# A change to a kernel

A Trainium2 kernel in raw Bass for eight cores. Each change is traced through the code before it is run; then its result is given, and at the end why.

## The inputs

The reference program's inputs, by name, type and shape, before any split over the cores:

~~~text
dense_ctx: float32 [1024, 16]
ids: int32 [1024, 39]
tbl_0: float32 [1000, 32]
tbl_1: float32 [1250, 32]
tbl_2: float32 [1000, 32]
tbl_3: float32 [1250, 32]
tbl_4: float32 [1000, 32]
tbl_5: float32 [1250, 32]
tbl_6: float32 [12500, 32]
tbl_7: float32 [1000, 32]
tbl_8: float32 [12500, 32]
tbl_9: float32 [12500, 32]
tbl_10: float32 [12500, 32]
tbl_11: float32 [125000, 32]
tbl_12: float32 [1250, 32]
tbl_13: float32 [1000, 32]
tbl_14: float32 [12500, 32]
tbl_15: float32 [125000, 32]
tbl_16: float32 [1250, 32]
tbl_17: float32 [1250, 32]
tbl_18: float32 [125000, 32]
tbl_19: float32 [12500, 32]
tbl_20: float32 [125000, 32]
tbl_21: float32 [125000, 32]
tbl_22: float32 [12500, 32]
tbl_23: float32 [12500, 32]
tbl_24: float32 [1250, 32]
tbl_25: float32 [1000, 32]
tbl_26: float32 [125000, 32]
tbl_27: float32 [12500, 32]
tbl_28: float32 [12500, 32]
tbl_29: float32 [12500, 32]
tbl_30: float32 [1000, 32]
tbl_31: float32 [1250, 32]
tbl_32: float32 [1000, 32]
tbl_33: float32 [1000, 32]
tbl_34: float32 [12500, 32]
tbl_35: float32 [1250, 32]
tbl_36: float32 [12500, 32]
tbl_37: float32 [1250, 32]
tbl_38: float32 [12500, 32]
W_top1: float32 [208, 512]
b_top1: float32 [512]
W_top2: float32 [512, 256]
b_top2: float32 [256]
W_top3: float32 [256, 1]
L0_rec_W1: float32 [1521, 128]
L0_rec_W2: float32 [2496, 128]
~~~

## The kernel

This version passes the check below. Lines that stand in the diff are not repeated here, as marked.

~~~python
from contextlib import ExitStack
import numpy as np
import concourse.bass as bass
from concourse import mybir
# ... lines 5 to 10 stand in the diff
B = B_ALL // CORES
K1, K2 = 128, 128
H = K1 // 2
DENSE = 16
TOP1, TOP2 = 512, 256
P = 128
Q = P // D
R = 4
BLOCK = Q * R
NBLK = B // BLOCK
NB = R * P
A = P // BLOCK
GATHERS = -(-F // A)
FPAD = GATHERS * A
PARTS = 3
PF = PARTS * FPAD
GROUPS = 3
GF = GROUPS * F
SHIFTS = [4, 3]
# ... lines 30 to 70 stand in the diff
            return ctx.enter_context(nc.sbuf_tensor(name, shape, dt))
        def pb(name, shape):
            return ctx.enter_context(nc.psum_tensor(name, shape, F32))
        def sem(name):
            return ctx.enter_context(nc.semaphore(name))
        ids_raw = sb("ids_raw", [P, NBLK + 1, GATHERS], mybir.dt.int32)
        idx = sb("idx", [P, NBLK, GATHERS], mybir.dt.int32)
# ... lines 78 to 135 stand in the diff
        parts_ready = sem("parts_ready")
        xt_in_psum = sem("xt_in_psum")
# ... lines 138 to 146 stand in the diff
        h1_turned = sem("h1_turned")
        h1_ready = sem("h1_ready")
# ... lines 149 to 370 stand in the diff
        def _(pe):
# ... lines 372 to 499 stand in the diff
    nc = bacc.Bacc("TRN2", target_bir_lowering=False, num_devices=1)
    per_core = [{} for _ in range(CORES)]
    def give(name, a, split=False):
        whole = None if split else np.ascontiguousarray(a)
        for core, arrays in enumerate(per_core):
            arrays[name] = np.ascontiguousarray(a[core]) if split else whole
        a = per_core[0][name]
        return nc.dram_tensor(name, a.shape, mybir.dt.from_np(a.dtype), kind="ExternalInput").ap()
    tables = [np.asarray(inputs[f"tbl_{f}"]) for f in range(F)]
    fields = np.minimum(np.arange(FPAD), F - 1)
    ids = np.asarray(inputs["ids"])[:, fields].reshape(CORES, NBLK, Q, R, GATHERS, A)
    ids = ids.transpose(0, 2, 3, 5, 1, 4).reshape(CORES, P, NBLK, GATHERS)
    start = np.concatenate([[0], np.cumsum([len(t) for t in tables])]).astype(np.int32)[fields]
    start = np.tile(start.reshape(GATHERS, A).T, (BLOCK, 1))
    ids = np.concatenate([ids, np.broadcast_to(start[None, :, None], (CORES, P, 1, GATHERS))], axis=2)
    w1 = np.asarray(inputs["L0_rec_W1"]).reshape(F, F, K1)
    forward = np.zeros((GF, CHUNKS, H), w1.dtype)
    mirrored = np.zeros((GF, CHUNKS, H), w1.dtype)
    for p in range(RIGHTS):
        for s in range(SHIFTS[p]):
            i, j = pair_fields(p, s)
            forward[:, chunk(s, p)], mirrored[:, chunk(s, p)] = w1[i, j, 0:H], w1[j, i, 0:H]
    forward[(GROUPS - 1) * F:, chunk(0, RIGHTS - 1)] = 0
    mirrored[(GROUPS - 1) * F:, chunk(0, RIGHTS - 1)] = 0
    w2 = np.asarray(inputs["L0_rec_W2"]).reshape(F, H, K2)
    w2_rows = np.zeros((P, I2, K2), w2.dtype)
    for odd in range(2):
        steps = len(range(odd, F, 2))
        w2_rows[odd * H:(odd + 1) * H, :steps] = w2[odd::2].transpose(1, 0, 2)
    kept = np.zeros((2, P, KEPT_STEPS, K1 - H), w1.dtype)
    for at, n, i in kept_places():
        kept[0, at:at + i + 1, n] = w1[i, :i + 1, H:]
        kept[1, at:at + i, n] = w1[:i, i, H:]
    out = nc.dram_tensor("out", (B, 1), F32, kind="ExternalOutput").ap()
    dlrm_tower(
        nc, give("ids", ids, split=True), give("table", np.concatenate(tables)),
        give("one_hot", one_hot()), give("identity", np.eye(P, dtype=np.float32)),
        give("w1_pairs", forward), give("w1_mirrored", mirrored),
        give("w1_kept", kept[0]), give("w1_kept_mirrored", kept[1]), give("w2", w2_rows),
        give("w_top1", np.asarray(inputs["W_top1"])),
        give("b_top1", np.asarray(inputs["b_top1"]).reshape(M1, P).T),
        give("w_top2", np.asarray(inputs["W_top2"]).reshape(M1, P, TOP2).transpose(1, 0, 2)),
        give("b_top2", np.asarray(inputs["b_top2"]).reshape(M2, P).T),
        give("w_top3", np.asarray(inputs["W_top3"]).reshape(M2, P).T),
        give("dense_t", np.asarray(inputs["dense_ctx"]).reshape(CORES, B, DENSE).transpose(0, 2, 1), split=True), out)
    results = run_bass_kernel_spmd(nc, per_core, core_ids=list(range(CORES))).results
    return np.concatenate([results[core]["out"] for core in range(CORES)], axis=0)
~~~

## The check

Each version is built for the chip and then run in the instruction-level simulator with its race detector on. The run must end, and the outputs must be finite and agree with the reference within bounds. A version can fail by a data race, a semaphore race, a deadlock, NaN or inf, wrong values, a read of memory that it has not written, or a refusal by the build. The simulator fills memory that was never written with NaN and refuses most reads of bytes that still belong to an earlier tile.

## Change 1, to the kernel above

~~~diff
--- before.py
+++ after.py
@@ -5,6 +5,7 @@
 from concourse.alu_op_type import AluOpType as ALU
 F32 = mybir.dt.float32
 BF16 = mybir.dt.bfloat16
+U16 = mybir.dt.uint16
 ACT = mybir.ActivationFunctionType
 CORES = 8
 B_ALL, F, D = 1024, 39, 32
@@ -30,41 +31,43 @@
 RIGHTS = len(SHIFTS)
 LEFTS = max(SHIFTS)
 CHUNKS = sum(SHIFTS)
-SHIFT_ROWS = 120
 HALF = NB // 2
 QF = Q * F
 GRAM = H + F
-DIAGS = 3
 RUNS = 2
 RRUN = R // RUNS
 I2 = -(-F // 2)
-LOW = D
-LOW_STEPS = LOW // 4
-HIGH_STEPS = -(-(F - LOW) // 2)
-KEPT_STEPS = LOW_STEPS + HIGH_STEPS
-KEPT_WAIT = 7
+KEPT_STEPS = I2
 M1, M2 = TOP1 // P, TOP2 // P
-EARLY = 2
 PIECES = [(0, GATHERS - 1), (GATHERS - 1, GATHERS)]
+UNITS = [(0, 1), (2, 3), (4, 5), (6,), (7,)]
+LEFT_BANKS = 3
+PROD_SLOTS = 4
+DIAGS = 4
+LEAD = 2
+ONE = 0x3F80
+def unit_of(n):
+    return next(u for u, blocks in enumerate(UNITS) if n in blocks)
 def partners(s):
     return sum(s < n for n in SHIFTS)
 def chunk(s, p):
     return sum(partners(t) for t in range(s)) + p
+def shift_of(c):
+    return next(s for s in range(LEFTS) if c < chunk(s, partners(s)))
 def pair_fields(p, s):
     g, i = np.divmod(np.arange(GF), F)
     return (i + s) % F, (i + CHUNKS * g + sum(SHIFTS[:p + 1]) - 1) % F
 def kept_places():
-    low = [(LOW * (i % 4), i // 4, i) for i in range(LOW)]
-    high = [(H * ((i - LOW) % 2), LOW_STEPS + (i - LOW) // 2, i) for i in range(LOW, F)]
-    return low + high
+    return [(H * (i % 2), i // 2, i) for i in range(F)]
 def one_hot():
-    out = np.zeros((PF, 1 + RIGHTS, P), np.float32)
-    arrays = [np.arange(P) % F] + [pair_fields(p, 0)[1] for p in range(RIGHTS)]
+    out = np.zeros((P, LEFTS + RIGHTS + 1, P), np.uint16)
+    arrays = [pair_fields(0, s)[0] for s in range(LEFTS)] + [pair_fields(p, 0)[1] for p in range(RIGHTS)]
     for n, field in enumerate(arrays):
         for part in range(PARTS):
-            out[part * FPAD + field, n, np.arange(len(field))] = 1.0
+            out[part * FPAD + field, n, np.arange(GF)] = ONE
+    out[np.arange(P), LEFTS + RIGHTS, np.arange(P)] = ONE
     return out
-def dlrm_tower(nc, ids, table, one_hot_sel, identity, w1_pairs, w1_mirrored, w1_kept, w1_kept_mirrored,
+def dlrm_tower(nc, ids, table, one_hot_bits, identity, w1_pairs, w1_mirrored, w1_kept, w1_kept_mirrored,
                w2, w_top1, b_top1, w_top2, b_top2, w_top3, dense_t, out):
     with ExitStack() as ctx:
         def sb(name, shape, dt=F32):
@@ -78,58 +81,64 @@
         rows = sb("rows", [P, NBLK, GATHERS, D])
         xh = sb("xh", [P, NBLK, R, H + PF])
         xt = sb("xt", [PF, 2, NB], BF16)
-        left = sb("left", [P, 2, LEFTS, NB])
-        prod = sb("prod", [GF, 2, CHUNKS, NB])
-        h1t = sb("h1t", [P, 2, HALF])
+        right = sb("right", [P, 2, RIGHTS, NB])
+        prod = sb("prod", [GF, PROD_SLOTS, CHUNKS, NB])
+        h1t = sb("h1t", [P, 2, NB])
         xdiag = sb("xdiag", [P, DIAGS, R, Q, F])
         gh = sb("gh", [P, I2, NBLK, Q, R])
         gx = sb("gx", [P, KEPT_STEPS, NBLK, Q, R])
-        sel = sb("sel", [PF, 1 + RIGHTS, P], BF16)
+        bits = sb("bits", [P, LEFTS + RIGHTS + 1, P], U16)
         ident = sb("ident", [P, P])
-        ident_b = sb("ident_b", [P, P], BF16)
         w1s = sb("w1s", [GF, CHUNKS, H])
+        w1a = sb("w1a", [GF, CHUNKS, H])
+        w1b = sb("w1b", [GF, CHUNKS, H])
         w2s = sb("w2s", [P, I2, K2])
         w1k = sb("w1k", [P, KEPT_STEPS, K1 - H])
         w1k_a = sb("w1k_a", [P, KEPT_STEPS, K1 - H])
         w1k_b = sb("w1k_b", [P, KEPT_STEPS, K1 - H])
-        wt1a = sb("wt1a", [K2, TOP1])
-        wt1b = sb("wt1b", [H + DENSE, TOP1])
+        wt1_2 = sb("wt1_2", [K2, TOP1])
+        wt1_1 = sb("wt1_1", [P, TOP1])
+        wt1_d = sb("wt1_d", [DENSE, TOP1])
         wt2 = sb("wt2", [P, M1, TOP2])
         wt3 = sb("wt3", [P, M2])
         bt1 = sb("bt1", [P, M1])
         bt2 = sb("bt2", [P, M2])
-        z2 = sb("z2", [K2, B])
-        z1 = sb("z1", [H + DENSE, B])
+        dense = sb("dense", [DENSE, B])
+        z = sb("z", [P, 2, B])
         t1 = sb("t1", [P, M1, B])
         t2 = sb("t2", [P, M2, B])
         y = sb("y", [1, B])
-        sel_raw = sb("sel_raw", [PF, 1 + RIGHTS, P])
-        w1a = sb("w1a", [GF, CHUNKS, H])
-        w1b = sb("w1b", [GF, CHUNKS, H])
-        ps_right = pb("ps_right", [P, 2, RIGHTS, NB])
-        ps_main = pb("ps_main", [P, 2, NB])
-        ps_left = pb("ps_left", [P, NB])
+        ps_left = pb("ps_left", [P, LEFT_BANKS, NB])
+        ps_turn = pb("ps_turn", [P, NB])
+        ps_main = pb("ps_main", [P, NB])
+        ps_h1 = pb("ps_h1", [P, NB])
         ps_gram = pb("ps_gram", [P, NB])
-        ps_xt = ps_left[:].bitcast(BF16)[0:PF, 0:NB]
+        ps_z = pb("ps_z", [P, NB])
+        ps_xt = ps_turn[:].bitcast(BF16)[0:PF, 0:NB]
         high = xh[:].bitcast(BF16)[:, :, :, 2 * H + 1::2]
-        banks = ps_right[:].rearrange("p s r n -> p (s r) n")
-        NBANKS = 2 * RIGHTS
-        gram_banks = [ps_left, ps_gram]
-        def gram_of(k):
-            src = gram_banks[k][:, 0:RRUN * QF].rearrange("j (r q i) -> j i q r", r=RRUN, q=Q)
-            return src, slice(k * RRUN, (k + 1) * RRUN)
+        picks = bits[:].bitcast(BF16)
+        ident_b = picks[:, LEFTS + RIGHTS, :]
+        z2_at, z1_at = slice(0, B), slice(B, 2 * B)
+        top1_bank = [ps_left[:, m, 0:B] for m in range(LEFT_BANKS)] + [ps_main[:, 0:B]]
+        top2_bank = [ps_turn[:, 0:B], ps_gram[:, 0:B]]
+        def gram_bank(v):
+            return ps_gram if v % 2 == 0 else ps_h1
+        def gram_of(v):
+            src = gram_bank(v)[:, 0:RRUN * QF].rearrange("j (r q i) -> j i q r", r=RRUN, q=Q)
+            n, k = divmod(v, RUNS)
+            return src, n, slice(k * RRUN, (k + 1) * RRUN)
         ids_in = sem("ids_in")
-        consts_in = sem("consts_in")
+        bits_in = sem("bits_in")
+        w1_in = sem("w1_in")
+        ident_in = sem("ident_in")
         weights_in = sem("weights_in")
         idx_ready = sem("idx_ready")
         gathered = [[sem(f"gathered{n}_{piece}") for piece in range(len(PIECES))] for n in range(NBLK)]
         out_done = sem("out_done")
         diag_zeroed = sem("diag_zeroed")
-        sel_ready = sem("sel_ready")
-        ident_ready = sem("ident_ready")
+        gx_zeroed = sem("gx_zeroed")
         w1_added = sem("w1_added")
         w1_ready = sem("w1_ready")
-        gx_zeroed = sem("gx_zeroed")
         w1k_ready = sem("w1k_ready")
         x_turned = sem("x_turned")
         rest_ready = sem("rest_ready")
@@ -138,9 +147,8 @@
         xt_ready = sem("xt_ready")
         diag_ready = sem("diag_ready")
         left_in_psum = sem("left_in_psum")
-        left_ready = sem("left_ready")
-        shifted = [[sem(f"shifted{n}_{s}") for s in range(LEFTS)] for n in range(2)]
         right_in_psum = sem("right_in_psum")
+        right_ready = sem("right_ready")
         prod_ready = sem("prod_ready")
         prod_used = sem("prod_used")
         h1t_ready = sem("h1t_ready")
@@ -149,222 +157,235 @@
         gram_full = sem("gram_full")
         gh_ready = sem("gh_ready")
         gx_ready = sem("gx_ready")
-        bank_full = sem("bank_full")
-        bank_read = sem("bank_read")
+        z_full = sem("z_full")
+        z2_ready = sem("z2_ready")
+        z1_ready = sem("z1_ready")
+        top_full = sem("top_full")
+        by_act = sem("by_act")
+        by_dve = sem("by_dve")
+        y_ready = sem("y_ready")
         block = ctx.enter_context(nc.Block())
-        order = ([("sum2",), ("kept",)] + [("top1", m) for m in range(M1)] + [("top2", m) for m in range(M2)]
-                 + [("top3", 0)])
-        use = {what: n for n, what in enumerate(order)}
-        bank = {what: banks[:, n % NBANKS] for what, n in use.items()}
-        bank["kept",] = ps_main[:, NBLK % 2]
-        fourth = [slice(n * I2 // 4, (n + 1) * I2 // 4) for n in range(4)]
-        weights = [(w2s[:, fourth[0]], w2[:, fourth[0]]), (bt1[:], b_top1),
-                   (w2s[:, fourth[1]], w2[:, fourth[1]]), (bt2[:], b_top2),
-                   (w2s[:, fourth[2]], w2[:, fourth[2]]), (wt3[:], w_top3),
-                   (w2s[:, fourth[3]], w2[:, fourth[3]]), (z1[H:], dense_t),
-                   (w1k_a[:], w1_kept), (wt1b[0:H], w_top1[0:H]),
-                   (w1k_b[:], w1_kept_mirrored), (wt1b[H:], w_top1[H + K2:]),
-                   (wt1a[:], w_top1[H:H + K2]), (wt2[:], w_top2)]
-        PER_BLOCK = 2
+        weights = [(w2s[:], w2), (w1k_a[:], w1_kept), (w1k_b[:], w1_kept_mirrored),
+                   (wt2[:], w_top2), (wt1_2[:], w_top1[H:H + K2]),
+                   (wt1_1[0:H], w_top1[0:H]), (wt1_1[H:], w_top1[0:H]), (wt1_d[:], w_top1[H + K2:]),
+                   (dense[:], dense_t), (bt1[:], b_top1), (bt2[:], b_top2), (wt3[:], w_top3)]
+        W_ALL = 16 * len(weights)
+        PER_BLOCK = 3
         @block.sync
         def _(sp):
             sp.dma_start(ids_raw[:], ids).then_inc(ids_in, 16)
-            for dst, src in ((ident[:], identity), (sel_raw[:], one_hot_sel), (w1a[:], w1_pairs),
-                             (w1b[:], w1_mirrored)):
-                sp.dma_start(dst, src).then_inc(consts_in, 16)
-            for n in range(NBLK):
-                sp.wait_ge(left_ready, n + 1)
-                if n >= 2:
-                    sp.wait_ge(prod_ready, LEFTS * (n - 1))
-                for s in range(1, LEFTS):
-                    sp.dma_start(left[0:SHIFT_ROWS, n % 2, s], left[s:s + SHIFT_ROWS, n % 2, 0])\
-                      .then_inc(shifted[n % 2][s], 16)
+            sp.dma_start(bits[:], one_hot_bits).then_inc(bits_in, 16)
+            sp.dma_start(w1a[:], w1_pairs).then_inc(w1_in, 16)
+            sp.dma_start(w1b[:], w1_mirrored).then_inc(w1_in, 16)
+            sp.dma_start(ident[:], identity).then_inc(ident_in, 16)
+            for n in range(-(-len(weights) // PER_BLOCK)):
+                sp.wait_ge(prod_ready, LEFTS * (n + 1))
                 for dst, src in weights[PER_BLOCK * n:PER_BLOCK * (n + 1)]:
                     sp.dma_start(dst, src).then_inc(weights_in, 16)
         @block.gpsimd
         def _(pool):
+            def gather(n, g):
+                piece = next(k for k, (first, end) in enumerate(PIECES) if first <= g < end)
+                nc.gpsimd.indirect_dma_start(
+                    rows[:, n, g, :], None, table,
+                    bass.IndirectOffsetOnAxis(ap=idx[:, n, g:g + 1], axis=0)).then_inc(gathered[n][piece], 16)
+            def pace(n, g):
+                p = LEFTS * (n - LEAD)
+                if g == 2:
+                    pool.wait_ge(parts_ready, len(PIECES) * (n - LEAD + 2))
+                else:
+                    pool.wait_ge(prod_ready, p + (g if g > 2 else g + 1))
             pool.wait_ge(idx_ready, 1)
             for n in range(NBLK):
-                for piece, (first, end) in enumerate(PIECES):
-                    for g in range(first, end):
-                        nc.gpsimd.indirect_dma_start(
-                            rows[:, n, g, :], None, table,
-                            bass.IndirectOffsetOnAxis(ap=idx[:, n, g:g + 1], axis=0)).then_inc(gathered[n][piece], 16)
+                for g in range(GATHERS):
+                    if n >= LEAD:
+                        pace(n, g)
+                    gather(n, g)
         @block.vector
         def _(dve):
             dve.wait_ge(ids_in, 16)
             nc.vector.tensor_tensor(idx[:], ids_raw[:, 0:NBLK], ids_raw[:, NBLK:].broadcast_to([P, NBLK, GATHERS]),
                                     ALU.add).then_inc(idx_ready, 1)
+            nc.vector.memset(gx[D:H], 0.0).then_inc(gx_zeroed, 1)
             nc.vector.memset(xdiag[:], 0.0).then_inc(diag_zeroed, 1)
-            nc.vector.memset(gx[D:H, LOW_STEPS:], 0.0).then_inc(gx_zeroed, 1)
-            dve.wait_ge(consts_in, 64)
+            dve.wait_ge(w1_in, 32)
             nc.vector.tensor_tensor(w1s[:], w1a[:], w1b[:], ALU.add).then_inc(w1_added, 1)
             dve.wait_ge(w1_added, 1)
             same = chunk(SHIFTS[0] - 1, 0)
             nc.vector.tensor_copy(w1s[0:F, same, :], w1a[0:F, same, :]).then_inc(w1_ready, 1)
-            def x_part(n, part, piece):
+            def x_part(part, piece):
                 first, end = PIECES[piece]
                 return slice(H + part * FPAD + first * A, H + part * FPAD + end * A)
             def high_half(n, part, piece):
-                at = x_part(n, part, piece)
+                at = x_part(part, piece)
                 return high[:, n, :, at.start - H:at.stop - H]
             def turn(n, piece):
                 first, end = PIECES[piece]
                 dve.wait_ge(gathered[n][piece], 16 * (end - first))
-                nc.vector.transpose(xh[:, n, :, x_part(n, 0, piece)].rearrange("p r (g a) -> p g r a", a=A),
+                nc.vector.transpose(xh[:, n, :, x_part(0, piece)].rearrange("p r (g a) -> p g r a", a=A),
                                     rows[:, n, first:end].rearrange("p g (r a) -> p g r a", a=A)).then_inc(x_turned, 1)
             def split_once(n, piece):
                 dve.wait_ge(x_turned, len(PIECES) * n + piece + 1)
-                nc.vector.tensor_tensor(xh[:, n, :, x_part(n, 1, piece)], xh[:, n, :, x_part(n, 0, piece)],
+                nc.vector.tensor_tensor(xh[:, n, :, x_part(1, piece)], xh[:, n, :, x_part(0, piece)],
                                         high_half(n, 0, piece), ALU.subtract).then_inc(rest_ready, 1)
             def split_twice(n, piece):
                 dve.wait_ge(rest_ready, len(PIECES) * n + piece + 1)
-                nc.vector.tensor_tensor(xh[:, n, :, x_part(n, 2, piece)], xh[:, n, :, x_part(n, 1, piece)],
+                nc.vector.tensor_tensor(xh[:, n, :, x_part(2, piece)], xh[:, n, :, x_part(1, piece)],
                                         high_half(n, 1, piece), ALU.subtract).then_inc(parts_ready, 1)
             def bring(n):
-                pieces = range(len(PIECES))
-                if n == 0:
-                    for piece in pieces:
-                        turn(n, piece)
-                        split_once(n, piece)
-                        split_twice(n, piece)
-                else:
-                    for piece in pieces:
-                        turn(n, piece)
-                    for piece in pieces:
-                        split_once(n, piece)
-                    for piece in pieces:
-                        split_twice(n, piece)
+                for piece in range(len(PIECES)):
+                    turn(n, piece)
+                    split_once(n, piece)
+                    split_twice(n, piece)
             def products(n, s):
+                dve.wait_ge(left_in_psum, LEFTS * n + s + 1)
                 if s == 0:
-                    dve.wait_ge(left_ready, n + 1)
-                    dve.wait_ge(right_in_psum, n + 1)
-                else:
-                    dve.wait_ge(shifted[n % 2][s], 16 * (n // 2 + 1))
-                if n >= 2:
-                    dve.wait_ge(prod_used, LEFTS * (n - 2) + s + 1)
+                    dve.wait_ge(right_ready, RIGHTS * (n + 1))
+                if n >= PROD_SLOTS:
+                    dve.wait_ge(prod_used, LEFTS * unit_of(n - PROD_SLOTS) + s + 1)
                 ps = partners(s)
-                nc.vector.tensor_tensor(prod[:, n % 2, chunk(s, 0):chunk(s, ps), :], ps_right[0:GF, n % 2, 0:ps, :],
-                                        left[0:GF, n % 2, s].unsqueeze(1).broadcast_to([GF, ps, NB]),
-                                        ALU.mult).then_inc(prod_ready, 1)
-            for n in range(-1, NBLK):
-                if 0 <= n:
-                    products(n, 0)
+                left = ps_left[0:GF, (LEFTS * n + s) % LEFT_BANKS]
+                nc.vector.tensor_tensor(prod[:, n % PROD_SLOTS, chunk(s, 0):chunk(s, ps), :],
+                                        left.unsqueeze(1).broadcast_to([GF, ps, NB]),
+                                        right[0:GF, n % 2, 0:ps, :], ALU.mult).then_inc(prod_ready, 1)
+            def move_gx(v):
+                dve.wait_ge(gram_full, v + 1)
+                src, n, r = gram_of(v)
+                for odd in range(2):
+                    steps = len(range(odd, F, 2))
+                    last = nc.vector.tensor_copy(gx[odd * H:odd * H + F, 0:steps, n, :, r], src[H:GRAM, odd::2])
+                last.then_inc(gx_ready, 1)
+            bring(0)
+            for n in range(NBLK):
+                products(n, 0)
+                products(n, 1)
                 if n + 1 < NBLK:
                     bring(n + 1)
-                if 0 <= n:
-                    for s in range(1, LEFTS):
-                        products(n, s)
-            dve.wait_ge(weights_in, 16 * len(weights))
-            nc.vector.tensor_tensor(w1k[:], w1k_a[:], w1k_b[:], ALU.add).then_inc(w1k_ready, 1)
-            for n, k in [(n, k) for n in (NBLK - 2, NBLK - 1) for k in range(RUNS)]:
-                dve.wait_ge(gram_full, RUNS * n + k + 1)
-                dve.wait_ge(gx_ready, RUNS * n + k)
-                src, r = gram_of(k)
-                for a in range(4):
-                    nc.vector.tensor_copy(gx[a * LOW:(a + 1) * LOW, 0:LOW_STEPS, n, :, r], src[H:H + LOW, a:LOW:4])
-                for odd in range(2):
-                    steps = len(range(LOW + odd, F, 2))
-                    last = nc.vector.tensor_copy(gx[odd * H:odd * H + F, LOW_STEPS:LOW_STEPS + steps, n, :, r],
-                                                 src[H:GRAM, LOW + odd::2])
-                last.then_inc(gx_ready, 1)
+                products(n, 2)
+                products(n, 3)
+                if n == NBLK - 2:
+                    dve.wait_ge(weights_in, W_ALL)
+                    nc.vector.tensor_tensor(w1k[:], w1k_a[:], w1k_b[:], ALU.add).then_inc(w1k_ready, 1)
+            move_gx(RUNS * (NBLK - 1))
+            move_gx(RUNS * (NBLK - 1) + 1)
+            dve.wait_ge(z_full, 1)
+            nc.vector.tensor_copy(z[:, 1, :], ps_z[:, z1_at]).then_inc(z1_ready, 1)
+            for full, dst, src, bias in ((2, t1[:, 1], top1_bank[1], bt1[:, 1:2]),
+                                         (4, t1[:, 3], top1_bank[3], bt1[:, 3:4]),
+                                         (6, t2[:, 1], top2_bank[1], bt2[:, 1:2])):
+                dve.wait_ge(top_full, full)
+                nc.vector.tensor_scalar(dst, src, bias, 0.0, op0=ALU.add, op1=ALU.max).then_inc(by_dve, 1)
         @block.scalar
         def _(act):
-            act.wait_ge(consts_in, 64)
-            nc.scalar.copy(ident_b[:], ident[:]).then_inc(ident_ready, 1)
-            nc.scalar.copy(sel[:], sel_raw[:]).then_inc(sel_ready, 1)
             def move_xt(n):
                 act.wait_ge(xt_in_psum, n + 1)
                 if n >= 2:
-                    act.wait_ge(right_in_psum, n - 1)
+                    act.wait_ge(left_in_psum, LEFTS * (n - 1))
                 nc.scalar.copy(xt[:, n % 2], ps_xt).then_inc(xt_ready, 1)
-            def move_left(n):
-                act.wait_ge(left_in_psum, n + 1)
+            def move_right(n, p):
+                act.wait_ge(right_in_psum, RIGHTS * n + p + 1)
                 if n >= 2:
-                    act.wait_ge(prod_ready, LEFTS * (n - 2) + 1)
-                    for s in range(1, LEFTS):
-                        act.wait_ge(shifted[n % 2][s], 16 * (n // 2))
-                nc.scalar.copy(left[:, n % 2, 0], ps_left[:]).then_inc(left_ready, 1)
+                    act.wait_ge(prod_ready, LEFTS * (n - 1))
+                nc.scalar.copy(right[:, n % 2, p], ps_turn[:]).then_inc(right_ready, 1)
+            def move_h1t(u):
+                act.wait_ge(prod_used, LEFTS * (u + 1))
+                if u >= 2:
+                    act.wait_ge(h1_turned, u - 1)
+                cols = slice(0, HALF * len(UNITS[u]))
+                nc.scalar.copy(h1t[:, u % 2, cols], ps_main[:, cols]).then_inc(h1t_ready, 1)
+            def move_h1(u):
+                act.wait_ge(h1_turned, u + 1)
+                first = UNITS[u][0]
+                if len(UNITS[u]) == 2:
+                    dst = xh[:, first:first + 2, :, 0:H]
+                    src = ps_h1[:].rearrange("p (r n k) -> p n r k", r=R, n=2)
+                else:
+                    dst = xh[:, first, :, 0:H].rearrange("p (b r) k -> p r b k", b=2)
+                    src = ps_h1[:, 0:HALF].rearrange("p (r b k) -> p r b k", r=R // 2, b=2)
+                nc.scalar.copy(dst, src).then_inc(h1_ready, 1)
+            def move_gh(v):
+                act.wait_ge(gram_full, v + 1)
+                src, n, r = gram_of(v)
+                for odd in range(2):
+                    steps = len(range(odd, F, 2))
+                    last = nc.scalar.copy(gh[odd * H:(odd + 1) * H, 0:steps, n, :, r], src[0:H, odd::2])
+                last.then_inc(gh_ready, 1)
+            def move_gx(v):
+                if v == 0:
+                    act.wait_ge(gx_zeroed, 1)
+                src, n, r = gram_of(v)
+                for odd in range(2):
+                    steps = len(range(odd, F, 2))
+                    last = nc.scalar.copy(gx[odd * H:odd * H + F, 0:steps, n, :, r], src[H:GRAM, odd::2])
+                last.then_inc(gx_ready, 1)
             def make_diag(n):
+                if n == 0:
+                    act.wait_ge(diag_zeroed, 1)
                 if n >= DIAGS:
                     act.wait_ge(gram_full, RUNS * (n - DIAGS + 1))
-                if n == 0:
-                    act.wait_ge(diag_zeroed, 1)
                 act.wait_ge(x_turned, len(PIECES) * (n + 1))
                 for q in range(Q):
                     at = slice(q * D, (q + 1) * D)
                     done = nc.scalar.copy(xdiag[at, n % DIAGS, :, q, :], xh[at, n, :, H:GRAM])
                 done.then_inc(diag_ready, 1)
-            def move_h1t(n):
-                act.wait_ge(prod_used, LEFTS * (n + 1))
-                if n >= 2:
-                    act.wait_ge(h1_turned, n - 1)
-                nc.scalar.copy(h1t[:, n % 2, :], ps_main[:, n % 2, 0:HALF]).then_inc(h1t_ready, 1)
-            def move_h1(n):
-                act.wait_ge(h1_turned, n + 1)
-                dst = xh[:, n, :, 0:H].rearrange("p (b r) k -> p r b k", b=2)
-                nc.scalar.copy(dst, ps_main[:, n % 2, HALF:NB].rearrange("p (r b k) -> p r b k", r=R // 2, b=2))\
-                  .then_inc(h1_ready, 1)
-            def move_gh(n, k):
-                act.wait_ge(gram_full, RUNS * n + k + 1)
-                src, r = gram_of(k)
-                for odd in range(2):
-                    steps = len(range(odd, F, 2))
-                    last = nc.scalar.copy(gh[odd * H:(odd + 1) * H, 0:steps, n, :, r], src[0:H, odd::2])
-                last.then_inc(gh_ready, 1)
-            def move_gx(n, k):
-                if n == 0 and k == 0:
-                    act.wait_ge(gx_zeroed, 1)
-                act.wait_ge(gram_full, RUNS * n + k + 1)
-                src, r = gram_of(k)
-                for a in range(4):
-                    nc.scalar.copy(gx[a * LOW:(a + 1) * LOW, 0:LOW_STEPS, n, :, r], src[H:H + LOW, a:LOW:4])
-                for odd in range(2):
-                    steps = len(range(LOW + odd, F, 2))
-                    last = nc.scalar.copy(gx[odd * H:odd * H + F, LOW_STEPS:LOW_STEPS + steps, n, :, r],
-                                          src[H:GRAM, LOW + odd::2])
-                last.then_inc(gx_ready, 1)
-            for n in range(-1, NBLK + 1):
-                gram_now = 0 <= n - 1
-                feed = n + 1 < NBLK
-                if gram_now:
-                    move_h1t(n - 1)
-                if feed:
+            def move_gram(n, k):
+                move_gh(RUNS * n + k)
+                move_gx(RUNS * n + k)
+            move_xt(0)
+            move_right(0, 0)
+            move_right(0, 1)
+            make_diag(0)
+            for n in range(NBLK - 2):
+                u = unit_of(n) - 1
+                if n % 2 == 0:
+                    if u >= 0:
+                        move_h1t(u)
                     move_xt(n + 1)
-                if n == NBLK:
-                    move_gh(n - 2, 0)
-                if 0 <= n - 2:
-                    move_gh(n - 2, 1)
-                if 0 <= n - 2 and n < NBLK:
-                    move_gx(n - 2, 1)
-                if feed:
-                    move_left(n + 1)
-                if gram_now:
-                    move_h1(n - 1)
-                if feed:
+                    if u >= 0:
+                        move_h1(u)
+                    move_right(n + 1, 0)
+                    if u >= 0:
+                        move_gram(n - 2, 0)
+                    move_right(n + 1, 1)
                     make_diag(n + 1)
-                if gram_now and n != NBLK - 1:
-                    move_gh(n - 1, 0)
-                if gram_now and n < NBLK - 1:
-                    move_gx(n - 1, 0)
-            move_gh(NBLK - 1, 1)
-            act.wait_ge(bank_full, use["sum2",] + 1)
-            nc.scalar.copy(z2[:], bank["sum2",][:, 0:B]).then_inc(bank_read, 1)
-            act.wait_ge(bank_full, use["kept",] + 1)
-            for half in range(2):
-                last = nc.scalar.copy(z1[0:K1 - H, half * B // 2:(half + 1) * B // 2],
-                                      bank["kept",][half * H:(half + 1) * H, 0:B // 2])
-            last.then_inc(bank_read, 1)
-            act.wait_ge(weights_in, 16 * len(weights))
-            for stage, count, dst, bias in (("top1", M1, t1, bt1), ("top2", M2, t2, bt2)):
-                for m in range(count):
-                    act.wait_ge(bank_full, use[stage, m] + 1)
-                    nc.scalar.activation(dst[:, m, :], bank[stage, m][:, 0:B], ACT.Relu,
-                                         bias=bias[:, m:m + 1]).then_inc(bank_read, 1)
-            last = use["top3", 0]
-            act.wait_ge(bank_full, last + 1)
-            nc.scalar.copy(y[:], bank["top3", 0][0:1, 0:B]).then_inc(bank_read, 1)
-            act.wait_ge(bank_read, last + 1)
+                    if u >= 0:
+                        move_gram(n - 2, 1)
+                else:
+                    if n >= 3:
+                        move_gram(n - 2, 0)
+                        move_gram(n - 2, 1)
+                    move_xt(n + 1)
+                    move_right(n + 1, 0)
+                    move_right(n + 1, 1)
+                    make_diag(n + 1)
+            move_h1t(2)
+            move_h1(2)
+            move_gram(4, 0)
+            move_gram(4, 1)
+            move_gram(5, 0)
+            move_gram(5, 1)
+            move_xt(7)
+            move_right(7, 0)
+            move_right(7, 1)
+            make_diag(7)
+            move_h1t(3)
+            move_h1(3)
+            move_gram(6, 0)
+            move_gram(6, 1)
+            move_h1t(4)
+            move_h1(4)
+            move_gh(14)
+            move_gh(15)
+            act.wait_ge(z_full, 1)
+            nc.scalar.copy(z[:, 0, :], ps_z[:, z2_at]).then_inc(z2_ready, 1)
+            for full, dst, src, bias in ((1, t1[:, 0], top1_bank[0], bt1[:, 0:1]),
+                                         (3, t1[:, 2], top1_bank[2], bt1[:, 2:3]),
+                                         (5, t2[:, 0], top2_bank[0], bt2[:, 0:1])):
+                act.wait_ge(top_full, full)
+                nc.scalar.activation(dst, src, ACT.Relu, bias=bias).then_inc(by_act, 1)
+            act.wait_ge(top_full, 7)
+            nc.scalar.copy(y[:], ps_h1[0:1, 0:B]).then_inc(y_ready, 1)
+            act.wait_ge(y_ready, 1)
             act.dma_start(out.rearrange("b o -> o b"), y[:]).then_inc(out_done, 16)
             act.wait_ge(out_done, 16)
         @block.tensor
@@ -372,128 +393,186 @@
             def turn_x(n):
                 pe.wait_ge(parts_ready, len(PIECES) * (n + 1))
                 if n >= 1:
-                    pe.wait_ge(left_ready, n)
-                if n >= 3:
-                    pe.wait_ge(gh_ready, RUNS * (n - 3) + 1)
-                    pe.wait_ge(gx_ready, RUNS * (n - 3) + 1)
+                    pe.wait_ge(right_ready, RIGHTS * n)
                 for r in range(R):
-                    last = nc.tensor.transpose(ps_xt[:, r * P:(r + 1) * P], high[:, n, r], ident_b[:])
+                    last = nc.tensor.transpose(ps_xt[:, r * P:(r + 1) * P], high[:, n, r], ident_b)
                 last.then_inc(xt_in_psum, 1)
-            def spread(n):
+            def spread_right(n, p):
                 pe.wait_ge(xt_ready, n + 1)
-                nc.tensor.matmul(ps_left[:], sel[:, 0, :], xt[:, n % 2, :], start=True, stop=True)\
-                  .then_inc(left_in_psum, 1)
-                if n >= 2:
-                    pe.wait_ge(prod_ready, LEFTS * (n - 1))
-                for p in range(RIGHTS):
-                    last = nc.tensor.matmul(ps_right[:, n % 2, p, :], sel[:, 1 + p, :], xt[:, n % 2, :],
+                if p >= 1:
+                    pe.wait_ge(right_ready, RIGHTS * n + p)
+                nc.tensor.matmul(ps_turn[:], picks[0:PF, LEFTS + p, :], xt[:, n % 2, :], start=True, stop=True)\
+                  .then_inc(right_in_psum, 1)
+            def spread_left(n, s):
+                pe.wait_ge(xt_ready, n + 1)
+                at = LEFTS * n + s
+                if at >= LEFT_BANKS:
+                    pe.wait_ge(prod_ready, at - LEFT_BANKS + 1)
+                nc.tensor.matmul(ps_left[:, at % LEFT_BANKS], picks[0:PF, s, :], xt[:, n % 2, :],
+                                 start=True, stop=True).then_inc(left_in_psum, 1)
+            def contract(u, chunks):
+                blocks = UNITS[u]
+                for c in chunks:
+                    s = shift_of(c)
+                    if c == 0 and u == 0:
+                        pe.wait_ge(w1_ready, 1)
+                    if c == 0 and u >= 1:
+                        pe.wait_ge(h1t_ready, u)
+                    pe.wait_ge(prod_ready, LEFTS * blocks[-1] + s + 1)
+                    for half in range(2):
+                        if len(blocks) == 2:
+                            cols, x = slice(0, NB), prod[:, blocks[half] % PROD_SLOTS, c, :]
+                        else:
+                            cols = slice(0, HALF)
+                            x = prod[:, blocks[0] % PROD_SLOTS, c, half * HALF:(half + 1) * HALF]
+                        last = nc.tensor.matmul(ps_main[half * H:(half + 1) * H, cols], w1s[:, c, :], x,
+                                                start=(c == 0), stop=(c == CHUNKS - 1))
+                    if c == chunk(s, partners(s)) - 1:
+                        last.then_inc(prod_used, 1)
+            def turn_h1(u):
+                if u == 0:
+                    pe.wait_ge(ident_in, 16)
+                pe.wait_ge(h1t_ready, u + 1)
+                if u >= 1:
+                    pe.wait_ge(gh_ready, RUNS * (UNITS[u - 1][-1] + 1))
+                    pe.wait_ge(gx_ready, RUNS * (UNITS[u - 1][-1] + 1))
+                for r in range(R * len(UNITS[u]) // 2):
+                    at = slice(r * P, (r + 1) * P)
+                    last = nc.tensor.transpose(ps_h1[:, at], h1t[:, u % 2, at], ident[:])
+                last.then_inc(h1_turned, 1)
+            def grams(n, k):
+                v = RUNS * n + k
+                pe.wait_ge(h1_ready, unit_of(n) + 1)
+                pe.wait_ge(diag_ready, n + 1)
+                if v >= 2:
+                    pe.wait_ge(gh_ready, v - 1)
+                    pe.wait_ge(gx_ready, v - 1)
+                for i in range(RRUN):
+                    r = k * RRUN + i
+                    last = nc.tensor.matmul(gram_bank(v)[0:GRAM, i * QF:(i + 1) * QF], xh[:, n, r, 0:GRAM],
+                                            xdiag[:, n % DIAGS, r].rearrange("p q i -> p (q i)"),
                                             start=True, stop=True)
-                last.then_inc(right_in_psum, 1)
-            def contract(n, s):
-                if n == 0 and s == 0:
-                    pe.wait_ge(w1_ready, 1)
-                if n >= 2 and s == 0:
-                    pe.wait_ge(h1_ready, n - 1)
-                pe.wait_ge(prod_ready, LEFTS * n + s + 1)
-                for c in range(chunk(s, 0), chunk(s, partners(s))):
-                    for half in range(2):
-                        last = nc.tensor.matmul(ps_main[half * H:(half + 1) * H, n % 2, 0:HALF], w1s[:, c, :],
-                                                prod[:, n % 2, c, half * HALF:(half + 1) * HALF],
-                                                start=(c == 0), stop=(c == CHUNKS - 1))
-                last.then_inc(prod_used, 1)
-            def turn_h1(n):
-                pe.wait_ge(h1t_ready, n + 1)
-                for r in range(R // 2):
-                    at = slice(r * P, (r + 1) * P)
-                    last = nc.tensor.transpose(ps_main[:, n % 2, HALF:NB][:, at], h1t[:, n % 2, at], ident[:])
-                last.then_inc(h1_turned, 1)
-            def grams(n):
-                pe.wait_ge(h1_ready, n + 1)
-                pe.wait_ge(diag_ready, n + 1)
-                pe.wait_ge(left_ready, min(n + 3, NBLK))
-                for k in range(RUNS):
-                    if n >= 1:
-                        pe.wait_ge(gh_ready, RUNS * (n - 1) + k + 1)
-                        pe.wait_ge(gx_ready, RUNS * (n - 1) + k + 1)
-                    for i in range(RRUN):
-                        r = k * RRUN + i
-                        last = nc.tensor.matmul(gram_banks[k][0:GRAM, i * QF:(i + 1) * QF], xh[:, n, r, 0:GRAM],
-                                                xdiag[:, n % DIAGS, r].rearrange("p q i -> p (q i)"),
-                                                start=True, stop=True)
-                    last.then_inc(gram_full, 1)
-            def sum2():
-                pe.wait_ge(prod_ready, LEFTS * NBLK)
-                pe.wait_ge(weights_in, 16 * len(weights))
-                pe.wait_ge(gh_ready, RUNS * NBLK)
-                for n in range(I2):
+                last.then_inc(gram_full, 1)
+            def sum2(steps, first, end):
+                if steps.start == 0:
+                    pe.wait_ge(weights_in, W_ALL)
+                    pe.wait_ge(gh_ready, RUNS * end)
+                for n in steps:
                     of = slice(0, P if 2 * n + 1 < F else H)
-                    last = nc.tensor.matmul(bank["sum2",][:, 0:B], w2s[of, n, :],
-                                            gh[of, n].rearrange("k j q r -> k (j q r)"),
+                    last = nc.tensor.matmul(ps_z[:, first * BLOCK:end * BLOCK], w2s[of, n, :],
+                                            gh[of, n, first:end].rearrange("k j q r -> k (j q r)"),
                                             start=(n == 0), stop=(n == I2 - 1))
-                last.then_inc(bank_full, 1)
-            def kept(half, steps):
-                if half == 0:
-                    pe.wait_ge(weights_in, 16 * len(weights))
+                return last
+            def kept(steps):
+                if steps.start == 0:
                     pe.wait_ge(w1k_ready, 1)
-                    pe.wait_ge(h1_ready, NBLK - 1)
-                pe.wait_ge(gx_ready, RUNS * (half + 1) * NBLK // 2)
+                    pe.wait_ge(gx_ready, RUNS * NBLK)
                 for n in steps:
-                    of = slice(0, P if n < LOW_STEPS else F if n == KEPT_STEPS - 1 else H + F)
-                    last = nc.tensor.matmul(bank["kept",][half * H:(half + 1) * H, 0:B // 2], w1k[of, n, :],
-                                            gx[of, n, half * NBLK // 2:(half + 1) * NBLK // 2]
-                                            .rearrange("k j q r -> k (j q r)"),
-                                            start=(n == 0), stop=(n == KEPT_STEPS - 1))
-                if half == 1:
-                    last.then_inc(bank_full, 1)
-            def top(stage, outputs, operands):
-                for k, (x, weight, made_by) in enumerate(operands):
-                    pe.wait_ge(bank_read, use[made_by] + 1)
-                    for m in outputs:
-                        c = use[stage, m]
-                        if k == 0 and c - NBANKS >= 0:
-                            pe.wait_ge(bank_read, c - NBANKS + 1)
-                        w = weight(m)
-                        last = nc.tensor.matmul(bank[stage, m][0:w.shape[-1], 0:B], w, x[:],
-                                                start=(k == 0), stop=(k == len(operands) - 1))
-                        if k == len(operands) - 1:
-                            last.then_inc(bank_full, 1)
-            pe.wait_ge(ident_ready, 1)
-            pe.wait_ge(sel_ready, 1)
-            for n in range(-1, NBLK + 1):
-                main = 0 <= n < NBLK
-                feed = n + 1 < NBLK
-                gram_now = 0 <= n - 1
-                if main and n + 1 <= EARLY:
-                    contract(n, 0)
-                if feed:
-                    turn_x(n + 1)
-                if gram_now and n + 1 <= EARLY:
-                    turn_h1(n - 1)
-                if main and n + 1 > EARLY:
-                    contract(n, 0)
-                if feed:
-                    spread(n + 1)
-                if gram_now and n + 1 > EARLY:
-                    turn_h1(n - 1)
-                if n == NBLK:
-                    kept(0, range(KEPT_WAIT))
-                if main:
-                    contract(n, 1)
-                if gram_now and n != NBLK - 1:
-                    grams(n - 1)
-                if main:
-                    for s in range(2, LEFTS):
-                        contract(n, s)
-                if n == NBLK - 1:
-                    grams(n - 1)
-            kept(0, range(KEPT_WAIT, KEPT_STEPS))
-            sum2()
-            kept(1, range(KEPT_STEPS))
-            top("top1", range(M1), [(z2, lambda m: wt1a[:, m * P:(m + 1) * P], ("sum2",)),
-                                    (z1, lambda m: wt1b[:, m * P:(m + 1) * P], ("kept",))])
-            top("top2", range(M2), [(t1[:, k], lambda m, k=k: wt2[:, k, m * P:(m + 1) * P], ("top1", k))
-                                    for k in range(M1)])
-            top("top3", range(1), [(t2[:, k], lambda m, k=k: wt3[:, k:k + 1], ("top2", k)) for k in range(M2)])
+                    of = slice(0, F if n == KEPT_STEPS - 1 else H + F)
+                    half = slice(n % 2 * H, (n % 2 + 1) * H)
+                    nc.tensor.matmul(ps_z[half, z1_at], w1k[of, n, :], gx[of, n].rearrange("k j q r -> k (j q r)"),
+                                     start=(n < 2), stop=(n >= KEPT_STEPS - 2))
+            def columns(m):
+                return slice(m * P, (m + 1) * P)
+            pe.wait_ge(bits_in, 16)
+            turn_x(0)
+            spread_right(0, 0)
+            spread_left(0, 0)
+            spread_right(0, 1)
+            spread_left(0, 1)
+            spread_left(0, 2)
+            for n in range(NBLK - 2):
+                f = n + 1
+                u = unit_of(n)
+                if n % 2 == 0:
+                    if n >= 2:
+                        contract(u - 1, range(4, 5))
+                    spread_left(n, 3)
+                    if n >= 2:
+                        contract(u - 1, range(5, CHUNKS))
+                    turn_x(f)
+                    if n >= 2:
+                        turn_h1(u - 1)
+                    spread_right(f, 0)
+                    if n >= 2:
+                        grams(n - 2, 0)
+                    spread_left(f, 0)
+                    spread_right(f, 1)
+                    spread_left(f, 1)
+                    if n >= 2:
+                        grams(n - 2, 1)
+                    spread_left(f, 2)
+                else:
+                    if n >= 3:
+                        grams(n - 2, 0)
+                    spread_left(n, 3)
+                    contract(u, range(0, 2))
+                    if n >= 3:
+                        grams(n - 2, 1)
+                    contract(u, range(2, 3))
+                    turn_x(f)
+                    contract(u, range(3, 4))
+                    spread_right(f, 0)
+                    spread_left(f, 0)
+                    spread_right(f, 1)
+                    spread_left(f, 1)
+                    spread_left(f, 2)
+            contract(2, range(4, 5))
+            spread_left(6, 3)
+            contract(2, range(5, CHUNKS))
+            turn_h1(2)
+            grams(4, 0)
+            grams(4, 1)
+            contract(3, range(0, 2))
+            grams(5, 0)
+            grams(5, 1)
+            contract(3, range(2, 4))
+            turn_x(7)
+            sum2(range(0, 4), 0, 6)
+            spread_right(7, 0)
+            spread_left(7, 0)
+            contract(3, range(4, 6))
+            spread_right(7, 1)
+            spread_left(7, 1)
+            contract(3, range(6, CHUNKS))
+            spread_left(7, 2)
+            sum2(range(4, 8), 0, 6)
+            spread_left(7, 3)
+            turn_h1(3)
+            contract(4, range(0, 2))
+            grams(6, 0)
+            contract(4, range(2, 4))
+            grams(6, 1)
+            contract(4, range(4, 6))
+            sum2(range(8, 12), 0, 6)
+            contract(4, range(6, CHUNKS))
+            sum2(range(12, 14), 0, 6)
+            turn_h1(4)
+            sum2(range(14, 16), 0, 6)
+            grams(7, 0)
+            grams(7, 1)
+            sum2(range(16, I2), 0, 6)
+            for m in range(M1):
+                nc.tensor.matmul(top1_bank[m], wt1_d[:, columns(m)], dense[:], start=True, stop=False)
+            kept(range(0, KEPT_STEPS))
+            sum2(range(0, I2), 6, 8).then_inc(z_full, 1)
+            pe.wait_ge(z1_ready, 1)
+            pe.wait_ge(z2_ready, 1)
+            for m in range(M1):
+                nc.tensor.matmul(top1_bank[m], wt1_1[:, columns(m)], z[:, 1, :], start=False, stop=False)
+                nc.tensor.matmul(top1_bank[m], wt1_2[:, columns(m)], z[:, 0, :], start=False, stop=True)\
+                  .then_inc(top_full, 1)
+            for k in range(M1):
+                pe.wait_ge(by_act if k % 2 == 0 else by_dve, k // 2 + 1)
+                for m in range(M2):
+                    last = nc.tensor.matmul(top2_bank[m], wt2[:, k, columns(m)], t1[:, k], start=(k == 0),
+                                            stop=(k == M1 - 1))
+                    if k == M1 - 1:
+                        last.then_inc(top_full, 1)
+            for k in range(M2):
+                pe.wait_ge(by_act if k == 0 else by_dve, 3)
+                last = nc.tensor.matmul(ps_h1[0:1, 0:B], wt3[:, k:k + 1], t2[:, k], start=(k == 0), stop=(k == M2 - 1))
+            last.then_inc(top_full, 1)
 def kernel(**inputs):
     from concourse import bacc
     from concourse.bass_utils import run_bass_kernel_spmd
~~~

### Trace

1. The diff, in order:
   - Constants: `UNITS`, `LEFT_BANKS = 3`, `PROD_SLOTS = 4`, `DIAGS = 4`, `KEPT_STEPS = I2 = 20`. The one-hot array becomes uint16 bits plus an identity.
   - SBUF: `left` goes; `right`, `bits`, the `wt1_*` tensors, `dense` and `z` come; `prod` and `h1t` grow.
   - PSUM: `ps_left` (3 banks), `ps_turn`, `ps_main`, `ps_h1`, `ps_gram`, `ps_z`.
   - Semaphores: new `bits_in`, `w1_in`, `ident_in`, `right_ready`, `z_full`, `z1_ready`, `z2_ready`, `top_full`, `by_act`, `by_dve`, `y_ready`.
   - SP: weight loads paced by `prod_ready`. Pool: `pace`.
   - DVE: products read PSUM lefts; last gx moves, z1 copy, part of the relus. ACT: the other moves. PE: units, gram banks, one z bank, new top layers.

2. Space. PSUM is 3+1+1+1+1+1 = 8 banks, exactly full. In SBUF, `prod` is 57344 bytes, `xh` 23552, and `gh`, `gx` and `w2s` 10240 each. The total comes to about 180 thousand bytes against roughly 208 KiB usable, so it fits.

3. Do the selectors have a writer? `bits` is 128 x 7 x 128. Slots 0..3 pick the lefts, 4 and 5 the rights, 6 is the identity. 0x3F80 is bf16 1.0. PE waits `bits_in` 16 first. `picks[0:PF, ...]` matches the 120 rows of `xt`. The right index has no s in it, so it agrees with `pair_fields(p, s)`.

4. `ps_turn` carries both x transposes and rights. `turn_x(n)` waits `right_ready` 2n. `spread_right(n, 0)` waits `xt_ready` n+1. `spread_right(n, 1)` waits 2n+1. Each overwrite follows the read before it. `move_right(2, 0)` waits `prod_ready` 4, so right slot 0 is free.

5. Left banks. `spread_left(0, 3)` has at=3, bank 0, and waits `prod_ready` 1. Block 3, s=2 has at=14, bank 2, and waits 12. The last has at=31, bank 1, and waits 29. Each count covers the product at-3 that read that bank.

6. Product slots. Block 4 waits `prod_used` 1..4, which is unit 0. Blocks 6 and 7 wait 5..8, which is unit 1 (blocks 2, 3). The units match the slots. In `contract` the two halves accumulate in different quadrants, and c=0 waits `h1t_ready` u before it restarts `ps_main`.

7. Can PE, DVE and ACT lock up? At n=1, `turn_x(2)` needs `bring(2)`, which follows `products(1, 1)`, whose lefts are already issued. At n=2, ACT does h1t(0), xt(3), h1(0), right(3,0), gram(0,0), right(3,1), diag(3), gram(0,1). PE issues the matching producers in that order, diag(3) apart. In the tail, `spread_left(6, 3)` waits 25, met by `products(6, 0)`, which needs `prod_used` 5. `sum2` needs `gh_ready` 12, raised before ACT reaches `move_xt(7)`. `turn_h1(4)` needs 14, raised by `move_gram(6, 1)`. Pool's gather(n, 4) waits `prod_ready` 4(n-1), and DVE reaches that before `bring(n)`. No cycle appears.

8. `ps_h1` holds h1 turns and odd grams. `turn_h1(1)` waits gh and gx 8? The expression is RUNS*(UNITS[0][-1]+1) = 4, i.e. v=0..3, which is all of unit 0. `grams` waits `h1_ready`, then v-1 of both moves. Closed.

9. `gx_ready` is raised by ACT for v=0..13 and by DVE for 14 and 15. DVE waits `gram_full` 15. That gram follows PE's wait for gx 14, so no DVE increment can stand in for an ACT one.

10. At v=14, ACT reads `src[0:H]` and DVE reads `src[H:GRAM]` of the same bank, perhaps together. Those are partitions 0..63 and 64..102. The Trainium skill, on PSUM, says that different quadrants of one bank run clean. Closed.

11. gx contents: `memset(gx[D:H])` zeroes rows 32..63, and copies refill 32..38. Steps below 19 read rows 0..102, all written. Step 19 reads only 39 rows. ACT waits `gx_zeroed` before its first copy.

12. `ps_z`: blocks 0..5 finish in columns 0..95 before `kept` starts. `kept` starts each half at n=0 and n=1 in different quadrants and finishes before the last `sum2` clears the bank's bits. No partial sum is open when bits are cleared. z1 holds even and odd steps in its halves, and `wt1_1` repeats `w_top1[0:H]` in both, so the sum is right.

13. How is `ps_z` read? DVE: `dve.wait_ge(z_full, 1)`, then `tensor_copy(z[:, 1, :], ps_z[:, z1_at])`. ACT: `act.wait_ge(z_full, 1)`, then `copy(z[:, 0, :], ps_z[:, z2_at])`. Columns 128..255 and 0..127 of fp32 are bytes 512..1023 and 0..511 of the same 2 KiB bank, on all 128 partitions. Does a line order them? `z1_ready` and `z2_ready` are awaited only by PE. DVE's prior work (move_gx 14, 15) and ACT's (move_gh 14, 15) both precede `z_full`, because `kept` and the last `sum2` wait for 16 of each. Both engines are therefore parked on one increment and start together. The Trainium skill's PSUM page counts this as a collision: ScalarE-read with VectorE-read in one bank and quadrant, disjoint columns included. The suspicion stands.

14. Top layers. Dense parts open four separate banks after `prod_ready` 32 and `h1t_ready` 5. ACT and DVE then read banks 0 and 1, and later 2 and `ps_main`. `top2_bank` uses `ps_turn` and `ps_gram`, both idle by z1 and z2. The waits `by_act` 1,2,3 and `by_dve` 1,2,3 match k. `ps_h1` for the last output is likewise free. The biases are covered through PE's `weights_in` wait.

15. The arithmetic, counts and slots hold, and no deadlock or unwritten read was found. The one open place is the pair of copies out of `ps_z`, released together on one bank with nothing between them. Disjoint read columns make it harmless to a purely byte-based test, so some doubt remains; by the bank rule it is a conflict. The forecast is a PSUM bank conflict at those two reads.

Verdict before the run: it fails with a data race (chance of passing: 46 in 100).

### Result

The version failed with a data race.

~~~text
PsumBankConflict: PSUM bank conflict (core 0): Activation READ(ps_z) and the earlier DVE READ(ps_z) both use PSUM bank 7, partitions 0-31, and nothing orders them: the earlier instruction is DVE instruction #91 and engine Activation is only synchronized with DVE instructions through #90.
Prior Instruction I-429 : DVE TensorCopy wait:S[z_full]>=1 out=[dt.float32@z_set+128:[[256, 128], [1, 128]]] in=[dt.float32@ps_z_set+128:[[512, 128], [1, 128]]]  update:S[z1_ready]++1
Current Instruction I-650 : ACT TensorCopy wait:S[z_full]>=1 out=[dt.float32@z_set:[[256, 128], [1, 128]]] in=[dt.float32@ps_z_set:[[512, 128], [1, 128]]]  update:S[z2_ready]++1
~~~

## Trying a fix

Step 13 found it: I-429 (DVE, columns 128 to 255) and I-650 (ACT, columns 0 to 127) read `ps_z`, bank 7, after the same `z_full`; ACT knows DVE only through #90, not #91. A repair can order the reads; ACT can wait for `z1_ready`.

~~~diff
--- before.py
+++ after.py
@@ -378,4 +378,5 @@
             move_gh(15)
             act.wait_ge(z_full, 1)
+            act.wait_ge(z1_ready, 1)
             nc.scalar.copy(z[:, 0, :], ps_z[:, z2_at]).then_inc(z2_ready, 1)
             for full, dst, src, bias in ((1, t1[:, 0], top1_bank[0], bt1[:, 0:1]),
~~~

`z1_ready` is raised when the DVE copy completes, so the ACT read follows it in every quadrant. DVE needs nothing from ACT after `z_full`, so the wait cannot lock up, and no count or space changes. In the top layers ACT and DVE read different banks, each after its own `top_full` count. What remains is a second fault in those layers or in the values, which the first may have hidden. Chance of passing: 88 in 100.

The patched version passed the check.

The pass confirms that waiting for `z1_ready` cures the fault and that the remaining layers and values hold in the simulator; the patched version was not run on a chip. It gives up only the overlap of the two z copies. The forecast's "DVE needs nothing from ACT after `z_full`" holds for the z1 copy alone: DVE's later `top_full` waits need PE, which first waits for `z2_ready`.

## Why change 1 failed

The deciding rule stands in the Trainium skill's PSUM page: two engines must not use one bank and quadrant at once, reads against reads and disjoint columns included. Before the change, `sum2` and `kept` had separate banks and ACT alone copied both.

A chip would likely be harmed: the page reports a `PSUM_COLLISION` error and mostly wrong data for overlapping ScalarE and VectorE reads. This kernel was not run on one.

The trace in hindsight. The forecast was right, and step 13 decided it. The result settles the doubt of step 15: disjoint columns do not excuse the pair.

Step 10 holds too. It sets ACT's partitions 0 to 63 against DVE's 64 to 102, which lie in different quadrants of one bank. The patched version keeps that sharing and passes, so quadrants separate two readers where columns do not.

To carry over. When a change lets ACT and DVE evacuate two results after one shared PE count, check that the results lie in different PSUM banks or quadrants, or that one read waits for the other; disjoint columns of one bank are not enough, even for two reads.
